# A change to a kernel

A Trainium2 kernel in raw Bass. Each change is traced through the code before it is run; then its result is given, and at the end why.

## The inputs

From the reference program:

~~~python
kernel_name = 'mk_adaln_d1_jaxref_r8_dc63f4'
~~~

The reference program's inputs, by name, type and shape:

~~~text
L0_attn_x: float32 [2, 1024, 128]
L0_attn_Wq: float32 [128, 128]
L0_attn_bq: float32 [128]
L0_attn_Wk: float32 [128, 128]
L0_attn_bk: float32 [128]
L0_attn_Wv: float32 [128, 128]
L0_attn_bv: float32 [128]
L0_attn_Wo: float32 [128, 128]
L0_attn_bo: float32 [128]
L0_ffn_router_w: float32 [128, 16]
L0_ffn_router_b: float32 [16]
L0_ffn_w1: float32 [16, 128, 256]
L0_ffn_b1: float32 [16, 256]
L0_ffn_w2: float32 [16, 256, 128]
L0_ffn_b2: float32 [16, 128]
L0_c: float32 [2, 128]
L0_wmod: float32 [128, 768]
~~~

## The kernel

This version passes the check below. Parts that the changes do not touch are left out, as marked.

~~~python
from contextlib import ExitStack
import concourse.bass as bass
from concourse import mybir
F32 = mybir.dt.float32
F32R = mybir.dt.float32r
BF16 = mybir.dt.bfloat16
ALU = mybir.AluOpType
ACT = mybir.ActivationFunctionType
AX = mybir.AxisListType
P = 128
B, T, C = 2, 1024, 128
H, D = 16, 8
E, I = 16, 256
TOPK = 4
TB = 512
NBLK = B * T // TB
NT = B * T // P
BT = TB // P
HG = 4
NG = H // HG
KT = T // P
NSTEP = NBLK * NG
VW = 32
TERMS = 6
ROWS = D * TERMS
SHIFT = 64
NSHIFT = 2
UNITS = KT * HG
MAXU = HG * BT
RING = 8
NBUF = 3
Q_PART = (0, 0, 0, 1, 1, 2)
K_PART = (0, 1, 2, 0, 1, 0)
ICH = I // P
EPS = 1e-5
LOOPS = (NSTEP - 4) // NBUF
MAX_PLAN = (2, 2, 2, 2, 2, 2, 2, 2)
SHIFT_AT = (3, 5, 6)
MAX_FROM = tuple(sum(MAX_PLAN[:k]) for k in range(KT + 1))
def block_program(nc: bass.Bass, x, wqkT, bqk, wvT, bv, woT, bo, router_w, router_b, w1, b1T, w2, b2,
                  cT, wmod, cos, sin, ident, identb, select, out):
    ctx = ExitStack()
    with ctx:
        def sb(name, shape, dt=F32):
            return ctx.enter_context(nc.sbuf_tensor(name, shape, dt))
        passing = ExitStack()
        projecting = ExitStack()
        def sbp(name, shape, dt=F32):
            return projecting.enter_context(nc.sbuf_tensor(name, shape, dt))
        def sba(name, shape, dt=F32):
            return passing.enter_context(nc.sbuf_tensor(name, shape, dt))
        def psum(name, shape, dt=F32):
            return ctx.enter_context(nc.psum_tensor(name, shape, dt))
        def sem(name):
            return ctx.enter_context(nc.semaphore(name))
        q_rows = nc.dram_tensor("q_rows", [NBLK, H * D, TERMS, TB], BF16, kind="Internal").ap()
        k_rows = nc.dram_tensor("k_rows", [B, H * D, TERMS, T], BF16, kind="Internal").ap()
        x_sb = sb("x_sb", [P, NT, C])
        xn = sb("xn", [P, NT, C])
        id_f = sb("id_f", [P, P])
        id_b = sb("id_b", [P, P], BF16)
        wqk_sb = sb("wqk_sb", [P, 4, C])
        bqk_sb = sb("bqk_sb", [P, 4])
        wv_sb = sb("wv_sb", [P, C])
        bv_sb = sb("bv_sb", [P, C])
# ... lines 66 to 69 left out
        cT_sb = sb("cT_sb", [P, B])
# ... lines 71 to 75 left out
        ones_w = sb("ones_w", [P, P])
        wmod_sb = sb("wmod_sb", [P, 6, C])
        mod = sb("mod", [P, 6, B])
        raw_a = sb("raw_a", [P, B, C])
        sgn = sb("sgn", [P, B, C])
        mag = sb("mag", [P, B, C])
        ga_b = sb("ga_b", [P, B, C])
        gsgn = sb("gsgn", [P, B])
        gmag = sb("gmag", [P, B])
        gb_c = sb("gb_c", [P, B])
# ... lines 86 to 88 left out
        neg_half = sb("neg_half", [P, NT])
# ... lines 90 to 115 left out
        cos_sb = sbp("cos_sb", [P, T])
        sin_sb = sbp("sin_sb", [P, T])
# ... lines 118 to 127 left out
        q_part = sba("q_part", [P, 3, NBLK, TB], BF16)
        k_part = sba("k_part", [P, 3, NBLK, TB], BF16)
        v_all = sba("v_all", [P, NT, H * D])
        Qs = [sba(f"Qs{i}", [P, HG, TB], BF16) for i in range(NBUF)]
        Ks = [sba(f"Ks{i}", [P, HG, T], BF16) for i in range(NBUF)]
        Vs = [sba(f"Vs{i}", [P, KT, HG, VW]) for i in range(NBUF)]
        zrow = sba("zrow", [NSHIFT, HG * TB], BF16)
        prob = sba("prob", [P, RING, TB])
        oT = sba("oT", [P, TB])
        passing.close()
# ... lines 138 to 146 left out
        bank_s = [psum(f"bank_s{i}", [P, TB]) for i in range(2)]
# ... lines 148 to 153 left out
        bank_h = [bank_m[0][:, 0:TB], bank_m[0][:, TB:2 * TB]]
        bank_c = [bank_m[1][:, 0:TB], bank_m[1][:, TB:2 * TB]]
        bank_r = bank_h
        in_consts = sem("in_consts")
        in_x = [sem(f"in_x{b}") for b in range(B)]
        in_rope = sem("in_rope")
        in_late = sem("in_late")
        zeroed = sem("zeroed")
        ones_ok = sem("ones_ok")
        silu_exp = sem("silu_exp")
        silu_step = sem("silu_step")
        silu_wide = sem("silu_wide")
        mod_mm = sem("mod_mm")
        mod_ok = sem("mod_ok")
# ... lines 168 to 184 left out
        rows_out = sem("rows_out")
# ... lines 186 to 240 left out
        N_MOD = 12
        GROUPS = (range(0, NBLK - 1), range(NBLK - 1, NBLK))
        TOP_BASE = (0, 2 * (NBLK - 1) * BT + 8, 2 * NBLK * BT + 16)
        N_CONST, N_LATE, N_ZEROED = 12, 5, 2 * NBUF + 3 + NBUF
        def wait(eng, s, value):
            if isinstance(value, int) and value <= 0:
                return
            eng.wait_ge(s, value)
        def by_steps(eng, first, count, body):
            lone = range(first, first + 2) if first == 0 else range(first + count - 2, first + count)
            rest = [m for m in range(first, first + count) if m not in lone]
            if first == 0:
                for m in lone:
                    body(m, m % NBUF)
            with eng.Fori(0, len(rest) // NBUF) as i:
                for k in range(NBUF):
                    body(i * NBUF + (rest[0] + k), (rest[0] + k) % NBUF)
            if first != 0:
                for m in lone:
                    body(m, m % NBUF)
        def stage(sp, b, m, p):
            wait(sp, score_mm, (m - NBUF + 1) * UNITS)
            heads = bass.ds((m & (NG - 1)) * (HG * D), HG * D)
            sp.dma_start(Qs[p][0:ROWS, :, :], q_rows.rearrange("n r e t -> (n r) e t")[bass.ds(m * (HG * D), HG * D), :, :]
                         .rearrange("(h d) e t -> (d e) h t", h=HG)).then_inc(staged[p], 16)
            sp.dma_start(Ks[p][0:ROWS, :, :], k_rows[b, heads, :, :]
                         .rearrange("(h d) e t -> (d e) h t", h=HG)).then_inc(staged[p], 16)
            sp.dma_start(Qs[p][SHIFT:SHIFT + NSHIFT, :, :],
                         zrow[:, :].rearrange("p (h t) -> p h t", h=HG)).then_inc(staged[p], 16)
        def load_weights(sp, e, p):
            wait(sp, w_lo_ok, e - 1)
            sp.dma_start(w_st[p][:, 0, :],
                         w1[bass.ds(e, 1), :, :].rearrange("e c i -> (e c) i")).then_inc(w_in[p], 16)
            sp.dma_start(w_st[p][:, 1, :].rearrange("p (h c) -> p h c", h=ICH),
                         w2[bass.ds(e, 1), :, :].rearrange("e (h p) c -> p (e h) c", h=ICH)).then_inc(w_in[p], 16)
        def cut_weights(pool, e, p, nth):
            pool.wait_ge(w_in[p], nth * 32)
            wait(pool, y_mm, (e - 1) * NBLK)
            pool.tensor_tensor(w_hi[p][:, :, :], w_st[p][:, :, :],
                               ones_w[:, 0:1].unsqueeze(2).broadcast_to([P, 2, I]), ALU.mult).then_inc(w_hi_ok, 1)
            pool.tensor_tensor(bias[p][:, :], b1_sb[:, bass.ds(e * ICH, ICH)], ones_w[:, 0:ICH],
                               ALU.mult).then_inc(bias_ok, 1)
            pool.wait_ge(w_hi_ok, e + 1)
            pool.tensor_tensor(w_lo[p][:, :, :], w_st[p][:, :, :], w_hi[p][:, :, :].bitcast(F32),
                               ALU.subtract).then_inc(w_lo_ok, 1)
        block = ctx.enter_context(nc.Block())
        @block.sync
        def _(sp):
            x_t = x.rearrange("b (n p) c -> p (b n) c", p=P)
            for b in range(B):
                sp.dma_start(x_sb[:, b * KT:(b + 1) * KT, :], x_t[:, b * KT:(b + 1) * KT, :]).then_inc(in_x[b], 16)
            sp.dma_start(cT_sb[:, :], cT).then_inc(in_consts, 16)
            sp.dma_start(wmod_sb[:, :, :], wmod.rearrange("k (j c) -> k j c", j=6)).then_inc(in_consts, 16)
            sp.dma_start(id_f[:, :], ident).then_inc(in_consts, 16)
            sp.dma_start(id_b[:, :], identb).then_inc(in_consts, 16)
            sp.dma_start(wqk_sb[:, :, :], wqkT.rearrange("j c o -> c j o")).then_inc(in_consts, 16)
            sp.dma_start(bqk_sb[:, :], bqk).then_inc(in_consts, 16)
            sp.dma_start(wv_sb[:, :], wvT).then_inc(in_consts, 16)
            sp.dma_start(wo_sb[:, :], woT).then_inc(in_consts, 16)
            sp.dma_start(bv_sb[:, :], bv.partition_broadcast(P)).then_inc(in_consts, 16)
            sp.dma_start(bo_sb[:, :], bo.partition_broadcast(P)).then_inc(in_consts, 16)
            sp.dma_start(rw_sb[:, :], router_w).then_inc(in_consts, 16)
            sp.dma_start(rb_sb[:, :], router_b.partition_broadcast(P)).then_inc(in_consts, 16)
            sp.dma_start(cos_sb[:, :], cos).then_inc(in_rope, 16)
            sp.dma_start(sin_sb[:, :], sin).then_inc(in_rope, 16)
            sp.dma_start(b1_sb[:, :], b1T).then_inc(in_late, 16)
            for i in range(3):
                sp.dma_start(b2_sb[i * E:(i + 1) * E, :], b2).then_inc(in_late, 16)
            sp.dma_start(select_sb[:, :, :], select.rearrange("k (e m) -> k e m", e=E)).then_inc(in_late, 16)
            for b in range(B):
                sp.wait_ge(part_hi, 4 * (b + 1))
                sp.wait_ge(part_mid, 4 * (b + 1))
                sp.wait_ge(part_lo, 4 * (b + 1))
                for t in range(TERMS):
                    sp.dma_start(k_rows[b, :, t, :].rearrange("p (j t) -> p j t", j=2),
                                 k_part[:, K_PART[t], 2 * b:2 * b + 2, :]).then_inc(rows_out, 16)
                    sp.dma_start(q_rows[2 * b:2 * b + 2, :, t, :].rearrange("j p t -> p j t"),
                                 q_part[:, Q_PART[t], 2 * b:2 * b + 2, :]).then_inc(rows_out, 16)
                sp.wait_ge(rows_out, 16 * 2 * TERMS * (b + 1))
                if b == 0:
                    sp.wait_ge(zeroed, N_ZEROED)
                    sp.wait_ge(ones_ok, NBUF)
                by_steps(sp, b * 2 * NG, 2 * NG, lambda m, p, b=b: stage(sp, b, m, p))
            load_weights(sp, 0, 0)
            load_weights(sp, 1, 1)
            with sp.Fori(1, E // 2) as pair:
                for p in range(2):
                    load_weights(sp, pair * 2 + p, p)
            o_t = out.rearrange("b (n p) c -> p (b n) c", p=P)
            for n in range(NBLK):
                sp.wait_ge(out_ok, n + 1)
                sp.dma_start(o_t[:, n * BT:(n + 1) * BT, :], x1[:, n * BT:(n + 1) * BT, :]).then_inc(stored, 16)
            sp.wait_ge(stored, 16 * NBLK)
        @block.gpsimd
        def _(pool):
            for p in range(NBUF):
                pool.memset(Ks[p][:, :, :].bitcast(F32), 0.0).then_inc(zeroed, 1)
                pool.memset(Qs[p][:, :, :].bitcast(F32), 0.0).then_inc(zeroed, 1)
            pool.memset(zrow[:, :], 0.0).then_inc(zeroed, 1)
            pool.memset(neg_half[:, :], -0.5).then_inc(zeroed, 1)
            pool.memset(ones_w[:, :], 1.0).then_inc(zeroed, 1)
            pool.wait_ge(zeroed, 2 * NBUF + 3)
            for p in range(NBUF):
                pool.memset(Vs[p][:, :, :, :], 0.0).then_inc(zeroed, 1)
            for b in range(B):
                pool.wait_ge(ln_eps, b + 1)
                r = slice(b * KT, (b + 1) * KT)
                pool.tensor_tensor(rstd[:, r], veps[:, r], neg_half[:, r], ALU.pow).then_inc(ln_rstd, 1)
            pool.wait_ge(zeroed, N_ZEROED)
            for p in range(NBUF):
                pool.memset(Vs[p][:, :, :, D:D + 1], 1.0).then_inc(zeroed, 1)
            pool.wait_ge(zeroed, N_ZEROED + NBUF)
            def cut(n, w):
                k = 2 * n + w
                part = (q_part, k_part)[w]
                pool.wait_ge(part_hi, k + 1)
                wait(pool, part_mid, k - 1)
                wait(pool, part_lo, k - 1)
                pool.tensor_tensor(rest[:, w, :], roped[:, w, :], part[:, 0, n, :], ALU.subtract).then_inc(part_rest, 1)
                pool.wait_ge(part_rest, k + 1)
                pool.wait_ge(part_mid, k + 1)
                pool.tensor_tensor(part[:, 2, n, :], rest[:, w, :], part[:, 1, n, :], ALU.subtract).then_inc(part_lo, 1)
            for n in range(NBLK):
                for w in range(2):
                    cut(n, w)
            pool.wait_ge(mod_ok, N_MOD)
            for b in range(B):
                pool.tensor_tensor(wo_g[:, b, :], wo_sb[:, :], ga_b[:, b, :], ALU.mult).then_inc(gate_ok, 1)
                pool.tensor_tensor(bo_g[:, b, :], bo_sb[:, :], ga_b[:, b, :], ALU.mult).then_inc(gate_ok, 1)
            def stage_v(b, m, p):
                wait(pool, pv_mm, (m - NBUF + 1) * KT)
                pool.tensor_copy(Vs[p][:, :, :, 0:D],
                                 v_all[:, b * KT:(b + 1) * KT, bass.ds((m & (NG - 1)) * (HG * D), HG * D)]
                                 .rearrange("p k (h d) -> p k h d", h=HG)).then_inc(v_staged, 1)
            for b in range(B):
                pool.wait_ge(v_ok, 2 * (b + 1))
                if b == 0:
                    pool.wait_ge(gate_ok, 2 * B)
                    for c in range(B):
                        r = slice(c * KT, (c + 1) * KT)
                        pool.tensor_tensor(x_sb[:, r, :], x_sb[:, r, :],
                                           bo_g[:, c, :].unsqueeze(1).broadcast_to([P, KT, C]), ALU.add).then_inc(xbias_ok, 1)
                by_steps(pool, b * 2 * NG, 2 * NG, lambda m, p, b=b: stage_v(b, m, p))
            for gi, blocks in enumerate(GROUPS):
                pool.wait_ge(eps2, gi + 1)
                r = slice(blocks[0] * BT, (blocks[-1] + 1) * BT)
                pool.tensor_tensor(rstd[:, r], veps[:, r], neg_half[:, r], ALU.pow).then_inc(rstd2, 1)
            pool.wait_ge(in_late, 16 * N_LATE)
            cut_weights(pool, 0, 0, 1)
            cut_weights(pool, 1, 1, 1)
            with pool.Fori(1, E // 2) as pair:
                for p in range(2):
                    cut_weights(pool, pair * 2 + p, p, pair + 1)
        @block.scalar
        def _(act):
            act.wait_ge(in_consts, 16 * N_CONST)
            act.activation(silu_e[:, :], cT_sb[:, :], ACT.Exp, scale=-1.0).then_inc(silu_exp, 1)
            def modulate_h(n):
                b = n // 2
                act.wait_ge(xT_mm, n + 1)
                act.activation(hT[:, n * TB:(n + 1) * TB], bank_o[:, :], ACT.Identity,
                               bias=mod[:, 0, b:b + 1], scale=mod[:, 1, b:b + 1]).then_inc(hT_ok, 1)
            def first_parts(n):
                for w in range(2):
                    part = (q_part, k_part)[w]
                    act.wait_ge(rope_sum, 2 * n + w + 1)
                    act.copy(part[:, 0, n, :], roped[:, w, :]).then_inc(part_hi, 1)
                for w in range(2):
                    part = (q_part, k_part)[w]
                    act.wait_ge(part_rest, 2 * n + w + 1)
                    act.copy(part[:, 1, n, :], rest[:, w, :]).then_inc(part_mid, 1)
            act.wait_ge(mod_ok, 3)
            modulate_h(0)
            for n in range(NBLK):
                if n + 1 < NBLK:
                    modulate_h(n + 1)
                first_parts(n)
            def put_shift(m, q, hh):
                act.wait_ge(shift_tr, m * HG + hh + 1)
                act.copy(Qs[q][SHIFT:SHIFT + NSHIFT, hh, :], shift_psum).then_inc(shift_ok, 1)
            def act_step(n, p, first, last):
                for kt in range(KT):
                    wait(act, pv_mm, n * KT + kt - 1)
                    for hh in range(HG):
                        u = kt * HG + hh
# ... lines 426 to 438 left out
            def out_projection(n):
                act.wait_ge(a_tr, n + 1)
                act.copy(attnT[:, n, :], bank_w[n]).then_inc(aT_ok, 1)
# ... lines 442 to 453 left out
            def modulate_h2(n):
                b = n // 2
                act.wait_ge(x2_tr, n + 1)
                act.activation(h2f[:, n, :], bank_w[n], ACT.Identity,
                               bias=mod[:, 3, b:b + 1], scale=mod[:, 4, b:b + 1]).then_inc(h2_ok, 1)
                act.wait_ge(h2_ok, n + 1)
                act.copy(h2_hi[:, n * TB:(n + 1) * TB], h2f[:, n, :]).then_inc(h2hi_ok, 1)
            def route_exp(gi):
                r = slice(GROUPS[gi][0] * BT, (GROUPS[gi][-1] + 1) * BT)
                act.wait_ge(lmax_ok, 2 * (gi + 1))
                act.activation(ext[:, r, 0:E], shifted[:, r, :], ACT.Exp).then_inc(rexp_ok, 1)
            def take_weights(n):
                act.wait_ge(comb_tr, n + 1)
                act.copy(combT[0:3 * E, n * TB:(n + 1) * TB],
                         bank_w[n].bitcast(BF16)[0:3 * E, 0:TB]).then_inc(combT_ok, 1)
# ... lines 469 to 497 left out
            for n in range(NBLK):
                act.wait_ge(y_mm, E * NBLK)
                wait(act, y_tr, n - 1)
                act.activation(yT[:, n % 2, :], bank_y[n], ACT.Copy, scale=gb_c[:, n // 2:n // 2 + 1]).then_inc(yT_ok, 1)
        @block.vector
        def _(dve):
            dve.memset(ext[:, :, :], -1.0).then_inc(ext_init, 1)
            dve.memset(combT[:, :], 0.0).then_inc(pad_init, 1)
            dve.memset(b2_parts[:, :, :], 0.0).then_inc(pad_init, 1)
            for b in range(B):
                dve.wait_ge(in_x[b], 16)
                for t in range(b * KT, (b + 1) * KT):
                    dve.bn_stats(stats[:, t, :], x_sb[:, t, :]).then_inc(ln_stat, 1)
                dve.wait_ge(ln_stat, (b + 1) * KT)
                for t in range(b * KT, (b + 1) * KT):
                    dve.bn_aggr(mv[:, t, :], stats[:, t, :]).then_inc(ln_mv, 1)
                dve.wait_ge(ln_mv, (b + 1) * KT)
                r = slice(b * KT, (b + 1) * KT)
                dve.tensor_scalar(veps[:, r], mv[:, r, 1], EPS, None, ALU.add).then_inc(ln_eps, 1)
            dve.wait_ge(silu_exp, 1)
            dve.tensor_scalar(silu_d[:, :], silu_e[:, :], 1.0, None, ALU.add).then_inc(silu_step, 1)
            dve.wait_ge(silu_step, 1)
            dve.reciprocal(silu_r[:, :], silu_d[:, :]).then_inc(silu_step, 1)
            dve.wait_ge(silu_step, 2)
            dve.tensor_tensor(silu_c[:, :], silu_r[:, :], cT_sb[:, :], ALU.mult).then_inc(silu_step, 1)
            dve.wait_ge(silu_step, 3)
            dve.wait_ge(zeroed, N_ZEROED)
            for p in range(NBUF):
                dve.memset(Ks[p][SHIFT:SHIFT + NSHIFT, :, :], 1.0).then_inc(ones_ok, 1)
            for b in range(B):
                dve.tensor_scalar(silu_w[:, b, :], ones_w[:, :], silu_c[:, b:b + 1], None, ALU.mult).then_inc(silu_wide, 1)
            dve.wait_ge(mod_mm, 1)
            dve.tensor_copy(mod[:, :, :], bank_s[0][:, 0:6 * B].rearrange("p (j b) -> p j b", b=B)).then_inc(mod_ok, 1)
            dve.wait_ge(mod_ok, 1)
            for j in (1, 4):
                dve.tensor_scalar(mod[:, j, :], mod[:, j, :], 1.0, None, ALU.add).then_inc(mod_ok, 1)
            count = 3
            dve.wait_ge(mod_mm, 2)
            dve.tensor_copy(raw_a[:, :, :], bank_s[1][:, 0:B * C].rearrange("p (b c) -> p b c", b=B)).then_inc(mod_ok, 1)
            dve.wait_ge(mod_ok, 4)
            for raw, s2, mg, gate in ((raw_a[:, :, :], sgn[:, :, :], mag[:, :, :], ga_b[:, :, :]),
                                      (mod[:, 5, :], gsgn[:, :], gmag[:, :], gb_c[:, :])):
                base = 4 if gate.shape[-1] == C else 8
                dve.tensor_scalar(s2, raw, 0.0, 2.0, ALU.is_ge, ALU.mult).then_inc(mod_ok, 1)
                dve.scalar_tensor_tensor(out=mg, in0=raw, scalar=-1.0, in1=raw, op0=ALU.mult, op1=ALU.max).then_inc(mod_ok, 1)
                dve.wait_ge(mod_ok, base + 2)
                dve.tensor_scalar(mg, mg, 0.25, None, ALU.max).then_inc(mod_ok, 1)
                dve.wait_ge(mod_ok, base + 3)
                dve.scalar_tensor_tensor(out=gate, in0=s2, scalar=-1.0, in1=mg, op0=ALU.add, op1=ALU.mult).then_inc(mod_ok, 1)
            def normalise(b):
                dve.wait_ge(ln_rstd, b + 1)
                for t in range(b * KT, (b + 1) * KT):
                    dve.tensor_scalar(xn[:, t, :], x_sb[:, t, :], mv[:, t, 0:1], rstd[:, t:t + 1],
                                      ALU.subtract, ALU.mult).then_inc(ln_done, 1)
            def rope(n):
                half = slice((n % 2) * TB, (n % 2 + 1) * TB)
                for w in range(2):
                    k = 2 * n + w
                    wait(dve, rope_sum, k - 1)
                    dve.wait_ge(qk_mm, 2 * k + 1)
                    dve.scalar_tensor_tensor(out=rope_a[:, w, :], in0=bank_m[w][:, 0:TB], scalar=bqk_sb[:, 2 * w:2 * w + 1],
                                             in1=cos_sb[:, half], op0=ALU.add, op1=ALU.mult).then_inc(rope_half, 1)
                    dve.wait_ge(qk_mm, 2 * k + 2)
                    dve.scalar_tensor_tensor(out=rope_b[:, w, :], in0=bank_m[w][:, TB:2 * TB],
                                             scalar=bqk_sb[:, 2 * w + 1:2 * w + 2],
                                             in1=sin_sb[:, half], op0=ALU.add, op1=ALU.mult).then_inc(rope_half, 1)
                    dve.wait_ge(rope_half, 2 * k + 2)
                    wait(dve, part_hi, k - 1)
                    wait(dve, part_rest, k - 1)
                    dve.tensor_tensor(roped[:, w, :], rope_a[:, w, :], rope_b[:, w, :], ALU.add).then_inc(rope_sum, 1)
            def value_bias(n):
                dve.wait_ge(v_mm, n + 1)
                dve.tensor_tensor(v_all[:, n * BT:(n + 1) * BT, :], bank_x[:, :].rearrange("p (t c) -> p t c", t=BT),
                                  bv_sb[:, :].unsqueeze(1).broadcast_to([P, BT, C]), ALU.add).then_inc(v_ok, 1)
            normalise(0)
            dve.wait_ge(in_rope, 32)
            for n in range(NBLK):
                rope(n)
                if n == 0:
                    normalise(1)
                value_bias(n)
            dve.wait_ge(in_late, 16 * N_LATE)
            dve.wait_ge(pad_init, 2)
            rows = slice(0, 3 * E)
# ... lines 582 to 602 left out
            def divide(n, where):
                dve.wait_ge(o_tr, n + 1)
                wait(dve, attn_ok, n)
                o4 = bank_x[:, :].rearrange("p (t h w) -> p t h w", t=BT, h=HG)
                dve.reciprocal(rden[:, :].rearrange("p (t h) -> p t h", t=BT), o4[:, :, :, D]).then_inc(rden_ok, 1)
                dve.wait_ge(rden_ok, n + 1)
                dve.tensor_tensor(where, o4[:, :, :, 0:D],
                                  rden[:, :].rearrange("p (t h) -> p t h", t=BT).unsqueeze(3).broadcast_to([P, BT, HG, D]),
                                  ALU.mult).then_inc(attn_ok, 1)
            attn_g = attn[:, :, :].rearrange("p (n t) c -> p n t c", n=NBLK)
            def attn_at(n):
                return attn_g[:, bass.ds((n & (NSTEP - NG)) >> 2, 1), :, bass.ds((n & (NG - 1)) * (HG * D), HG * D)]\
                    .rearrange("p n t (h d) -> p (n t) h d", h=HG)
            def dve_step(n, p, first, last):
                for r in range(MAXU):
                    if not last:
                        maxima(n + 1, (p + 1) % NBUF, r)
                    if r == 4 and not first:
                        divide(n - 1, attn_at(n - 1))
# ... lines 622 to 648 left out
            def normalise2(gi):
                dve.wait_ge(rstd2, gi + 1)
                for t in range(GROUPS[gi][0] * BT, (GROUPS[gi][-1] + 1) * BT):
                    dve.tensor_scalar(xn[:, t, :], x1[:, t, :], mv[:, t, 0:1], rstd[:, t:t + 1],
                                      ALU.subtract, ALU.mult).then_inc(xn2, 1)
            def low_half(n):
                dve.wait_ge(h2hi_ok, n + 1)
                cols = slice(n * TB, (n + 1) * TB)
                dve.tensor_tensor(h2_lo[:, cols], h2f[:, n, :], h2_hi[:, cols].bitcast(F32), ALU.subtract).then_inc(h2lo_ok, 1)
            def route(gi):
# ... lines 659 to 661 left out
                for n in GROUPS[gi]:
                    b = slice(n * BT, (n + 1) * BT)
                    dve.wait_ge(route_mm, n + 1)
                    dve.tensor_tensor(logit[:, b, :], bank_w[n][:, 0:BT * E].rearrange("p (t e) -> p t e", t=BT),
                                      rb_sb[:, :].unsqueeze(1).broadcast_to([P, BT, E]), ALU.add).then_inc(logit_ok, 1)
                dve.wait_ge(logit_ok, GROUPS[gi][-1] + 1)
                dve.tensor_reduce(neg_lmax[:, r], logit[:, r, :], AX.X, ALU.max, negate=True).then_inc(lmax_ok, 1)
                dve.wait_ge(lmax_ok, 2 * gi + 1)
                dve.tensor_tensor(shifted[:, r, :], logit[:, r, :],
                                  neg_lmax[:, r].unsqueeze(2).broadcast_to([P, count, E]), ALU.add).then_inc(lmax_ok, 1)
                base = TOP_BASE[gi]
                dve.wait_ge(rexp_ok, gi + 1)
# ... lines 674 to 726 left out
            for n in range(NBLK):
                dve.wait_ge(y_tr, n + 1)
                r = slice(n * BT, (n + 1) * BT)
                dve.tensor_tensor(x1[:, r, :], bank_r[n % 2].rearrange("p (t c) -> p t c", t=BT), x1[:, r, :],
                                  ALU.add).then_inc(out_ok, 1)
        @block.tensor
        def _(pe):
            pe.wait_ge(in_consts, 16 * N_CONST)
            pe.wait_ge(silu_step, 3)
            for j in range(6):
                mm = pe.matmul(bank_s[0][:, j * B:(j + 1) * B], wmod_sb[:, j, :], silu_c[:, :], start=True, stop=True)
            mm.then_inc(mod_mm, 1)
            pe.wait_ge(silu_wide, B)
            for b in range(B):
                mm = pe.matmul(bank_s[1][:, b * C:(b + 1) * C], silu_w[:, b, :], wmod_sb[:, 2, :], start=True, stop=True)
            mm.then_inc(mod_mm, 1)
            def transpose_x(n):
                pe.wait_ge(ln_done, (n + 1) * BT)
                wait(pe, hT_ok, n)
                for t in range(BT):
                    mm = pe.transpose(bank_o[:, t * P:(t + 1) * P], xn[:, n * BT + t, :], id_f[:, :])
                mm.then_inc(xT_mm, 1)
            def project(n):
                cols = slice(n * TB, (n + 1) * TB)
                pe.wait_ge(hT_ok, n + 1)
                for w in range(2):
                    for j in range(2):
                        wait(pe, rope_half, 4 * (n - 1) + 2 * w + j + 1)
                        pe.matmul(bank_m[w][:, j * TB:(j + 1) * TB], wqk_sb[:, 2 * w + j, :], hT[:, cols],
                                  start=True, stop=True).then_inc(qk_mm, 1)
                wait(pe, v_ok, n)
                for t in range(BT):
                    tok = n * TB + t * P
                    mm = pe.matmul(bank_x[:, t * C:(t + 1) * C], hT[:, tok:tok + P], wv_sb[:, :], start=True, stop=True)
                mm.then_inc(v_mm, 1)
            transpose_x(0)
            for n in range(NBLK):
                if n + 1 < NBLK:
                    transpose_x(n + 1)
                project(n)
            def max_unit(m, q, r):
                hh, t = r // BT, r % BT
                wait(pe, max_ok, m * MAXU + r - 1)
                for half in range(2):
                    mm = pe.matmul(bank_m[r % 2][:, half * TB:(half + 1) * TB], Qs[q][:, hh, t * P:(t + 1) * P],
                                   Ks[q][:, hh, half * TB:(half + 1) * TB], start=True, stop=True)
                mm.then_inc(max_mm, 1)
            def turn_shift(m, q, hh):
                pe.wait_ge(shift_lo, m * HG + hh + 1)
                wait(pe, shift_ok, m * HG + hh)
                for t in range(BT):
                    mm = pe.transpose(shift_psum[:, t * P:(t + 1) * P], shift_parts[q][:, hh * BT + t, :], id_b[:, :])
                mm.then_inc(shift_tr, 1)
            def scores(n, p, kt, hh):
                u = kt * HG + hh
                wait(pe, exp_ok, n * UNITS + u - 1)
                if kt == 0:
                    pe.wait_ge(shift_ok, n * HG + hh + 1)
                pe.matmul(bank_s[u % 2][:, :], Ks[p][:, hh, kt * P:(kt + 1) * P], Qs[p][:, hh, :],
                          start=True, stop=True).then_inc(score_mm, 1)
            def products(n, p, kt):
                pe.wait_ge(exp_ok, n * UNITS + (kt + 1) * HG)
                if kt == 0:
                    pe.wait_ge(v_staged, n + 1)
                    wait(pe, oT_ok, n)
                for hh in range(HG):
                    mm = pe.matmul(bank_o[hh * VW:(hh + 1) * VW, :], Vs[p][:, kt, hh, :],
                                   prob[:, (kt * HG + hh) % RING, :], start=(kt == 0), stop=(kt == KT - 1))
                mm.then_inc(pv_mm, 1)
            def turn_sums(n):
                pe.wait_ge(oT_ok, n + 1)
                wait(pe, attn_ok, n)
                for t in range(BT):
                    mm = pe.transpose(bank_x[:, t * P:(t + 1) * P], oT[:, t * P:(t + 1) * P], id_f[:, :])
                mm.then_inc(o_tr, 1)
            def turn_attention(n):
                for t in range(BT):
                    mm = pe.transpose(bank_w[n][:, t * P:(t + 1) * P], attn[:, n * BT + t, :], id_f[:, :])
                mm.then_inc(a_tr, 1)
            def out_product(n):
                pe.wait_ge(gate_ok, 2 * B)
                pe.wait_ge(aT_ok, n + 1)
                for t in range(BT):
                    mm = pe.matmul(bank_w[n][:, t * C:(t + 1) * C], attnT[:, n, t * P:(t + 1) * P], wo_g[:, n // 2, :],
                                   start=True, stop=True)
                mm.then_inc(wo_mm, 1)
            def turn_normalised(n):
                pe.wait_ge(xn2, (n + 1) * BT)
                for t in range(BT):
                    mm = pe.transpose(bank_w[n][:, t * P:(t + 1) * P], xn[:, n * BT + t, :], id_f[:, :])
                mm.then_inc(x2_tr, 1)
            def router(n):
                pe.wait_ge(h2_ok, n + 1)
                for t in range(BT):
                    mm = pe.matmul(bank_w[n][:, t * E:(t + 1) * E], h2f[:, n, t * P:(t + 1) * P], rw_sb[:, :],
                                   start=True, stop=True)
                mm.then_inc(route_mm, 1)
            def turn_weights(n):
                pe.wait_ge(top_ok, TOP_BASE[1 if n in GROUPS[0] else 2])
                for t in range(BT):
                    mm = pe.transpose(bank_w[n].bitcast(BF16)[0:3 * E, t * P:(t + 1) * P],
                                      comb_parts[:, n * BT + t, :, :].rearrange("p a e -> p (a e)"), id_b[:, :])
                mm.then_inc(comb_tr, 1)
            def pe_step(n, p, turn, first, last):
                m, q = n + 1, (p + 1) % NBUF
                for kt in range(KT):
# ... lines 833 to 839 left out
                    if kt == 0 and not first:
                        turn_shift(n, p, HG - 1)
                    scores(n, p, kt, 2)
                    if kt > 0:
                        products(n, p, kt - 1)
                    elif not first:
                        products(n - 1, (p - 1) % NBUF, KT - 1)
                    if len(units) > 1:
                        max_unit(m, q, units.pop(0))
                    scores(n, p, kt, 3)
                    for r in units:
                        max_unit(m, q, r)
                    if kt == 1 and not first:
# ... lines 853 to 865 left out
            pe.wait_ge(v_ok, NBLK)
            pe.wait_ge(hT_ok, NBLK)
            pe.wait_ge(mod_ok, N_MOD)
            pe.wait_ge(staged[0], 48)
            for r in range(MAXU):
                max_unit(0, 0, r)
                if r % BT == BT - 1 and r > BT:
# ... lines 873 to 915 left out
            def expert_sum(s, k):
                n, p, q = k % NBLK, k // NBLK, k % 2
                for c in range(ICH):
                    part = slice(c * C, (c + 1) * C)
                    pe.wait_ge(ghi_ok, s * ICH + c + 1)
                    pe.matmul(bank_y[n], w_hi[p][:, 1, part], g_hi[:, q, c, :], start=False, stop=False, skip_group_check=True)
                    pe.matmul(bank_y[n], w_lo[p][:, 1, part], g_hi[:, q, c, :], start=False, stop=False, skip_group_check=True)
                    pe.wait_ge(glo_ok, s * ICH + c + 1)
                    mm = pe.matmul(bank_y[n], w_hi[p][:, 1, part], g_lo[:, q, c, :], start=False, stop=True, skip_group_check=True)
                mm.then_inc(y_mm, 1)
            LAST = 2 * NBLK - 1
# ... lines 927 to 942 left out
def kernel(L0_attn_x, L0_attn_Wq, L0_attn_bq, L0_attn_Wk, L0_attn_bk, L0_attn_Wv, L0_attn_bv, L0_attn_Wo, L0_attn_bo,
# ... lines 944 to 951 left out
    cos = np.tile(np.cos(angle).T, (2 * H, 1)).astype(f32)
    sin = np.tile(np.concatenate([-np.sin(angle).T, np.sin(angle).T]), (H, 1)).astype(f32)
# ... lines 954 to 983 left out
    for name, a in arrays.items():
        a = np.ascontiguousarray(a)
        feeds[f"in_{name}"] = a
        args.append(nc.dram_tensor(f"in_{name}", a.shape, mybir.dt.from_np(a.dtype), kind="ExternalInput").ap())
    args.append(nc.dram_tensor("out_dram", (B, T, C), F32, kind="ExternalOutput").ap())
# ... lines 989 to 992 left out
~~~

## The check

Each version is built for the chip and then run in the instruction-level simulator with its race detector on. The run must end, and the outputs must be finite and agree with the reference within bounds. A version can fail by a data race, a semaphore race, a deadlock, NaN or inf, wrong values, a read of memory that it has not written, or a refusal by the build. The simulator fills memory that was never written with NaN and refuses most reads of bytes that still belong to an earlier tile.

## Change 1, to the kernel above

~~~diff
--- before.py
+++ after.py
@@ -29,8 +29,8 @@
 MAXU = HG * BT
 RING = 8
 NBUF = 3
-Q_PART = (0, 0, 0, 1, 1, 2)
-K_PART = (0, 1, 2, 0, 1, 0)
+Q_ROWS = (slice(0, 5, 2), slice(1, 4, 2), slice(5, 6))
+K_ROWS = (slice(3, 6), slice(0, 2), slice(2, 3))
 ICH = I // P
 EPS = 1e-5
 LOOPS = (NSTEP - 4) // NBUF
@@ -131,6 +131,7 @@
         Qs = [sba(f"Qs{i}", [P, HG, TB], BF16) for i in range(NBUF)]
         Ks = [sba(f"Ks{i}", [P, HG, T], BF16) for i in range(NBUF)]
         Vs = [sba(f"Vs{i}", [P, KT, HG, VW]) for i in range(NBUF)]
+        ones_row = sba("ones_row", [NSHIFT, T], BF16)
         zrow = sba("zrow", [NSHIFT, HG * TB], BF16)
         prob = sba("prob", [P, RING, TB])
         oT = sba("oT", [P, TB])
@@ -154,12 +155,16 @@
         bank_h = [bank_m[0][:, 0:TB], bank_m[0][:, TB:2 * TB]]
         bank_c = [bank_m[1][:, 0:TB], bank_m[1][:, TB:2 * TB]]
         bank_r = bank_h
+        in_mod = sem("in_mod")
+        in_proj = sem("in_proj")
         in_consts = sem("in_consts")
         in_x = [sem(f"in_x{b}") for b in range(B)]
         in_rope = sem("in_rope")
         in_late = sem("in_late")
         zeroed = sem("zeroed")
+        const_ok = sem("const_ok")
         ones_ok = sem("ones_ok")
+        vones_ok = sem("vones_ok")
         silu_exp = sem("silu_exp")
         silu_step = sem("silu_step")
         silu_wide = sem("silu_wide")
@@ -241,16 +246,18 @@
         N_MOD = 12
         GROUPS = (range(0, NBLK - 1), range(NBLK - 1, NBLK))
         TOP_BASE = (0, 2 * (NBLK - 1) * BT + 8, 2 * NBLK * BT + 16)
-        N_CONST, N_LATE, N_ZEROED = 12, 5, 2 * NBUF + 3 + NBUF
+        N_MODIN, N_PROJ, N_CONST, N_LATE = 2, 5, 5, 5
+        N_ZEROED = 3 * NBUF + 2
         def wait(eng, s, value):
             if isinstance(value, int) and value <= 0:
                 return
             eng.wait_ge(s, value)
-        def by_steps(eng, first, count, body):
+        N_STORES = 3 * (1 + 2)
+        def by_steps(eng, first, count, body, begun=False):
             lone = range(first, first + 2) if first == 0 else range(first + count - 2, first + count)
             rest = [m for m in range(first, first + count) if m not in lone]
             if first == 0:
-                for m in lone:
+                for m in lone[begun:]:
                     body(m, m % NBUF)
             with eng.Fori(0, len(rest) // NBUF) as i:
                 for k in range(NBUF):
@@ -287,22 +294,26 @@
         @block.sync
         def _(sp):
             x_t = x.rearrange("b (n p) c -> p (b n) c", p=P)
-            for b in range(B):
-                sp.dma_start(x_sb[:, b * KT:(b + 1) * KT, :], x_t[:, b * KT:(b + 1) * KT, :]).then_inc(in_x[b], 16)
-            sp.dma_start(cT_sb[:, :], cT).then_inc(in_consts, 16)
-            sp.dma_start(wmod_sb[:, :, :], wmod.rearrange("k (j c) -> k j c", j=6)).then_inc(in_consts, 16)
-            sp.dma_start(id_f[:, :], ident).then_inc(in_consts, 16)
+            sp.dma_start(x_sb[:, 0:KT, :], x_t[:, 0:KT, :]).then_inc(in_x[0], 16)
+            sp.dma_start(cT_sb[:, :], cT).then_inc(in_mod, 16)
+            sp.dma_start(wmod_sb[:, :, :], wmod.rearrange("k (j c) -> k j c", j=6)).then_inc(in_mod, 16)
+            sp.dma_start(id_f[:, :], ident).then_inc(in_proj, 16)
+            sp.dma_start(wqk_sb[:, :, :], wqkT.rearrange("j c o -> c j o")).then_inc(in_proj, 16)
+            sp.dma_start(bqk_sb[:, :], bqk).then_inc(in_proj, 16)
+            sp.dma_start(cos_sb[:, :], cos).then_inc(in_rope, 16)
+            sp.dma_start(sin_sb[:, :], sin).then_inc(in_rope, 16)
+            sp.dma_start(wv_sb[:, :], wvT).then_inc(in_proj, 16)
+            sp.dma_start(bv_sb[:, :], bv.partition_broadcast(P)).then_inc(in_proj, 16)
+            sp.dma_start(x_sb[:, KT:2 * KT, :], x_t[:, KT:2 * KT, :]).then_inc(in_x[1], 16)
             sp.dma_start(id_b[:, :], identb).then_inc(in_consts, 16)
-            sp.dma_start(wqk_sb[:, :, :], wqkT.rearrange("j c o -> c j o")).then_inc(in_consts, 16)
-            sp.dma_start(bqk_sb[:, :], bqk).then_inc(in_consts, 16)
-            sp.dma_start(wv_sb[:, :], wvT).then_inc(in_consts, 16)
             sp.dma_start(wo_sb[:, :], woT).then_inc(in_consts, 16)
-            sp.dma_start(bv_sb[:, :], bv.partition_broadcast(P)).then_inc(in_consts, 16)
             sp.dma_start(bo_sb[:, :], bo.partition_broadcast(P)).then_inc(in_consts, 16)
             sp.dma_start(rw_sb[:, :], router_w).then_inc(in_consts, 16)
             sp.dma_start(rb_sb[:, :], router_b.partition_broadcast(P)).then_inc(in_consts, 16)
-            sp.dma_start(cos_sb[:, :], cos).then_inc(in_rope, 16)
-            sp.dma_start(sin_sb[:, :], sin).then_inc(in_rope, 16)
+            sp.wait_ge(zeroed, N_ZEROED)
+            for p in range(NBUF):
+                for hh in range(HG):
+                    sp.dma_start(Ks[p][SHIFT:SHIFT + NSHIFT, hh, :], ones_row[:, :]).then_inc(ones_ok, 16)
             sp.dma_start(b1_sb[:, :], b1T).then_inc(in_late, 16)
             for i in range(3):
                 sp.dma_start(b2_sb[i * E:(i + 1) * E, :], b2).then_inc(in_late, 16)
@@ -311,16 +322,23 @@
                 sp.wait_ge(part_hi, 4 * (b + 1))
                 sp.wait_ge(part_mid, 4 * (b + 1))
                 sp.wait_ge(part_lo, 4 * (b + 1))
-                for t in range(TERMS):
-                    sp.dma_start(k_rows[b, :, t, :].rearrange("p (j t) -> p j t", j=2),
-                                 k_part[:, K_PART[t], 2 * b:2 * b + 2, :]).then_inc(rows_out, 16)
-                    sp.dma_start(q_rows[2 * b:2 * b + 2, :, t, :].rearrange("j p t -> p j t"),
-                                 q_part[:, Q_PART[t], 2 * b:2 * b + 2, :]).then_inc(rows_out, 16)
-                sp.wait_ge(rows_out, 16 * 2 * TERMS * (b + 1))
-                if b == 0:
-                    sp.wait_ge(zeroed, N_ZEROED)
-                    sp.wait_ge(ones_ok, NBUF)
-                by_steps(sp, b * 2 * NG, 2 * NG, lambda m, p, b=b: stage(sp, b, m, p))
+                for heads in ((slice(0, HG * D), slice(HG * D, H * D)) if b == 0 else (slice(0, H * D),)):
+                    for part in range(3):
+                        terms = len(range(TERMS)[K_ROWS[part]])
+                        sp.dma_start(k_rows[b, heads, K_ROWS[part], :],
+                                     k_part[heads, part, 2 * b:2 * b + 2, :].rearrange("p j t -> p (j t)")
+                                     .unsqueeze(1).broadcast_to([heads.stop - heads.start, terms, T])).then_inc(rows_out, 16)
+                        terms = len(range(TERMS)[Q_ROWS[part]])
+                        for j in range(2):
+                            sp.dma_start(q_rows[2 * b + j, heads, Q_ROWS[part], :],
+                                         q_part[heads, part, 2 * b + j, :]
+                                         .unsqueeze(1).broadcast_to([heads.stop - heads.start, terms, TB])).then_inc(rows_out, 16)
+                    if b == 0 and heads.start == 0:
+                        sp.wait_ge(rows_out, 16 * N_STORES)
+                        sp.wait_ge(ones_ok, 16 * NBUF * HG)
+                        stage(sp, 0, 0, 0)
+                sp.wait_ge(rows_out, 16 * N_STORES * (b + 2))
+                by_steps(sp, b * 2 * NG, 2 * NG, lambda m, p, b=b: stage(sp, b, m, p), b == 0)
             load_weights(sp, 0, 0)
             load_weights(sp, 1, 1)
             with sp.Fori(1, E // 2) as pair:
@@ -333,23 +351,27 @@
             sp.wait_ge(stored, 16 * NBLK)
         @block.gpsimd
         def _(pool):
-            for p in range(NBUF):
-                pool.memset(Ks[p][:, :, :].bitcast(F32), 0.0).then_inc(zeroed, 1)
-                pool.memset(Qs[p][:, :, :].bitcast(F32), 0.0).then_inc(zeroed, 1)
+            pool.memset(neg_half[:, :], -0.5).then_inc(const_ok, 1)
+            pool.memset(ones_w[:, :], 1.0).then_inc(const_ok, 1)
             pool.memset(zrow[:, :], 0.0).then_inc(zeroed, 1)
-            pool.memset(neg_half[:, :], -0.5).then_inc(zeroed, 1)
-            pool.memset(ones_w[:, :], 1.0).then_inc(zeroed, 1)
-            pool.wait_ge(zeroed, 2 * NBUF + 3)
-            for p in range(NBUF):
-                pool.memset(Vs[p][:, :, :, :], 0.0).then_inc(zeroed, 1)
+            pool.memset(ones_row[:, :], 1.0).then_inc(zeroed, 1)
+            pool.memset(Ks[0][:, :, :].bitcast(F32), 0.0).then_inc(zeroed, 1)
+            pool.memset(Qs[0][:, :, :].bitcast(F32), 0.0).then_inc(zeroed, 1)
+            pool.wait_ge(const_ok, 2)
             for b in range(B):
                 pool.wait_ge(ln_eps, b + 1)
                 r = slice(b * KT, (b + 1) * KT)
                 pool.tensor_tensor(rstd[:, r], veps[:, r], neg_half[:, r], ALU.pow).then_inc(ln_rstd, 1)
+                if b == 0:
+                    for p in range(1, NBUF):
+                        pool.memset(Ks[p][:, :, :].bitcast(F32), 0.0).then_inc(zeroed, 1)
+                        pool.memset(Qs[p][:, :, :].bitcast(F32), 0.0).then_inc(zeroed, 1)
+                    for p in range(NBUF):
+                        pool.memset(Vs[p][:, :, :, :], 0.0).then_inc(zeroed, 1)
             pool.wait_ge(zeroed, N_ZEROED)
             for p in range(NBUF):
-                pool.memset(Vs[p][:, :, :, D:D + 1], 1.0).then_inc(zeroed, 1)
-            pool.wait_ge(zeroed, N_ZEROED + NBUF)
+                pool.memset(Vs[p][:, :, :, D:D + 1], 1.0).then_inc(vones_ok, 1)
+            pool.wait_ge(vones_ok, NBUF)
             def cut(n, w):
                 k = 2 * n + w
                 part = (q_part, k_part)[w]
@@ -364,6 +386,7 @@
                 for w in range(2):
                     cut(n, w)
             pool.wait_ge(mod_ok, N_MOD)
+            pool.wait_ge(in_consts, 16 * N_CONST)
             for b in range(B):
                 pool.tensor_tensor(wo_g[:, b, :], wo_sb[:, :], ga_b[:, b, :], ALU.mult).then_inc(gate_ok, 1)
                 pool.tensor_tensor(bo_g[:, b, :], bo_sb[:, :], ga_b[:, b, :], ALU.mult).then_inc(gate_ok, 1)
@@ -393,7 +416,7 @@
                     cut_weights(pool, pair * 2 + p, p, pair + 1)
         @block.scalar
         def _(act):
-            act.wait_ge(in_consts, 16 * N_CONST)
+            act.wait_ge(in_mod, 16 * N_MODIN)
             act.activation(silu_e[:, :], cT_sb[:, :], ACT.Exp, scale=-1.0).then_inc(silu_exp, 1)
             def modulate_h(n):
                 b = n // 2
@@ -410,11 +433,11 @@
                     act.wait_ge(part_rest, 2 * n + w + 1)
                     act.copy(part[:, 1, n, :], rest[:, w, :]).then_inc(part_mid, 1)
             act.wait_ge(mod_ok, 3)
-            modulate_h(0)
-            for n in range(NBLK):
-                if n + 1 < NBLK:
-                    modulate_h(n + 1)
-                first_parts(n)
+            for b in range(B):
+                for n in (2 * b, 2 * b + 1):
+                    modulate_h(n)
+                for n in (2 * b, 2 * b + 1):
+                    first_parts(n)
             def put_shift(m, q, hh):
                 act.wait_ge(shift_tr, m * HG + hh + 1)
                 act.copy(Qs[q][SHIFT:SHIFT + NSHIFT, hh, :], shift_psum).then_inc(shift_ok, 1)
@@ -504,7 +527,7 @@
             dve.memset(ext[:, :, :], -1.0).then_inc(ext_init, 1)
             dve.memset(combT[:, :], 0.0).then_inc(pad_init, 1)
             dve.memset(b2_parts[:, :, :], 0.0).then_inc(pad_init, 1)
-            for b in range(B):
+            def statistics(b):
                 dve.wait_ge(in_x[b], 16)
                 for t in range(b * KT, (b + 1) * KT):
                     dve.bn_stats(stats[:, t, :], x_sb[:, t, :]).then_inc(ln_stat, 1)
@@ -514,6 +537,7 @@
                 dve.wait_ge(ln_mv, (b + 1) * KT)
                 r = slice(b * KT, (b + 1) * KT)
                 dve.tensor_scalar(veps[:, r], mv[:, r, 1], EPS, None, ALU.add).then_inc(ln_eps, 1)
+            statistics(0)
             dve.wait_ge(silu_exp, 1)
             dve.tensor_scalar(silu_d[:, :], silu_e[:, :], 1.0, None, ALU.add).then_inc(silu_step, 1)
             dve.wait_ge(silu_step, 1)
@@ -521,9 +545,7 @@
             dve.wait_ge(silu_step, 2)
             dve.tensor_tensor(silu_c[:, :], silu_r[:, :], cT_sb[:, :], ALU.mult).then_inc(silu_step, 1)
             dve.wait_ge(silu_step, 3)
-            dve.wait_ge(zeroed, N_ZEROED)
-            for p in range(NBUF):
-                dve.memset(Ks[p][SHIFT:SHIFT + NSHIFT, :, :], 1.0).then_inc(ones_ok, 1)
+            dve.wait_ge(const_ok, 2)
             for b in range(B):
                 dve.tensor_scalar(silu_w[:, b, :], ones_w[:, :], silu_c[:, b:b + 1], None, ALU.mult).then_inc(silu_wide, 1)
             dve.wait_ge(mod_mm, 1)
@@ -531,19 +553,18 @@
             dve.wait_ge(mod_ok, 1)
             for j in (1, 4):
                 dve.tensor_scalar(mod[:, j, :], mod[:, j, :], 1.0, None, ALU.add).then_inc(mod_ok, 1)
-            count = 3
-            dve.wait_ge(mod_mm, 2)
-            dve.tensor_copy(raw_a[:, :, :], bank_s[1][:, 0:B * C].rearrange("p (b c) -> p b c", b=B)).then_inc(mod_ok, 1)
-            dve.wait_ge(mod_ok, 4)
-            for raw, s2, mg, gate in ((raw_a[:, :, :], sgn[:, :, :], mag[:, :, :], ga_b[:, :, :]),
-                                      (mod[:, 5, :], gsgn[:, :], gmag[:, :], gb_c[:, :])):
-                base = 4 if gate.shape[-1] == C else 8
-                dve.tensor_scalar(s2, raw, 0.0, 2.0, ALU.is_ge, ALU.mult).then_inc(mod_ok, 1)
-                dve.scalar_tensor_tensor(out=mg, in0=raw, scalar=-1.0, in1=raw, op0=ALU.mult, op1=ALU.max).then_inc(mod_ok, 1)
-                dve.wait_ge(mod_ok, base + 2)
-                dve.tensor_scalar(mg, mg, 0.25, None, ALU.max).then_inc(mod_ok, 1)
-                dve.wait_ge(mod_ok, base + 3)
-                dve.scalar_tensor_tensor(out=gate, in0=s2, scalar=-1.0, in1=mg, op0=ALU.add, op1=ALU.mult).then_inc(mod_ok, 1)
+            def gates():
+                dve.wait_ge(mod_mm, 2)
+                dve.tensor_copy(raw_a[:, :, :], bank_s[1][:, 0:B * C].rearrange("p (b c) -> p b c", b=B)).then_inc(mod_ok, 1)
+                dve.wait_ge(mod_ok, 4)
+                for base, raw, s2, mg, gate in ((4, raw_a[:, :, :], sgn[:, :, :], mag[:, :, :], ga_b[:, :, :]),
+                                                (8, mod[:, 5, :], gsgn[:, :], gmag[:, :], gb_c[:, :])):
+                    dve.tensor_scalar(s2, raw, 0.0, 2.0, ALU.is_ge, ALU.mult).then_inc(mod_ok, 1)
+                    dve.scalar_tensor_tensor(out=mg, in0=raw, scalar=-1.0, in1=raw, op0=ALU.mult, op1=ALU.max).then_inc(mod_ok, 1)
+                    dve.wait_ge(mod_ok, base + 2)
+                    dve.tensor_scalar(mg, mg, 0.25, None, ALU.max).then_inc(mod_ok, 1)
+                    dve.wait_ge(mod_ok, base + 3)
+                    dve.scalar_tensor_tensor(out=gate, in0=s2, scalar=-1.0, in1=mg, op0=ALU.add, op1=ALU.mult).then_inc(mod_ok, 1)
             def normalise(b):
                 dve.wait_ge(ln_rstd, b + 1)
                 for t in range(b * KT, (b + 1) * KT):
@@ -569,13 +590,20 @@
                 dve.wait_ge(v_mm, n + 1)
                 dve.tensor_tensor(v_all[:, n * BT:(n + 1) * BT, :], bank_x[:, :].rearrange("p (t c) -> p t c", t=BT),
                                   bv_sb[:, :].unsqueeze(1).broadcast_to([P, BT, C]), ALU.add).then_inc(v_ok, 1)
+            statistics(1)
             normalise(0)
+            dve.wait_ge(in_proj, 16 * N_PROJ)
             dve.wait_ge(in_rope, 32)
-            for n in range(NBLK):
-                rope(n)
-                if n == 0:
-                    normalise(1)
-                value_bias(n)
+            rope(0)
+            rope(1)
+            value_bias(0)
+            value_bias(1)
+            normalise(1)
+            rope(2)
+            rope(3)
+            value_bias(2)
+            value_bias(3)
+            gates()
             dve.wait_ge(in_late, 16 * N_LATE)
             dve.wait_ge(pad_init, 2)
             rows = slice(0, 3 * E)
@@ -662,6 +690,7 @@
                 for n in GROUPS[gi]:
                     b = slice(n * BT, (n + 1) * BT)
                     dve.wait_ge(route_mm, n + 1)
+                    dve.wait_ge(in_consts, 16 * N_CONST)
                     dve.tensor_tensor(logit[:, b, :], bank_w[n][:, 0:BT * E].rearrange("p (t e) -> p t e", t=BT),
                                       rb_sb[:, :].unsqueeze(1).broadcast_to([P, BT, E]), ALU.add).then_inc(logit_ok, 1)
                 dve.wait_ge(logit_ok, GROUPS[gi][-1] + 1)
@@ -731,7 +760,7 @@
                                   ALU.add).then_inc(out_ok, 1)
         @block.tensor
         def _(pe):
-            pe.wait_ge(in_consts, 16 * N_CONST)
+            pe.wait_ge(in_mod, 16 * N_MODIN)
             pe.wait_ge(silu_step, 3)
             for j in range(6):
                 mm = pe.matmul(bank_s[0][:, j * B:(j + 1) * B], wmod_sb[:, j, :], silu_c[:, :], start=True, stop=True)
@@ -754,16 +783,20 @@
                         wait(pe, rope_half, 4 * (n - 1) + 2 * w + j + 1)
                         pe.matmul(bank_m[w][:, j * TB:(j + 1) * TB], wqk_sb[:, 2 * w + j, :], hT[:, cols],
                                   start=True, stop=True).then_inc(qk_mm, 1)
+            def project_v(n):
                 wait(pe, v_ok, n)
                 for t in range(BT):
                     tok = n * TB + t * P
                     mm = pe.matmul(bank_x[:, t * C:(t + 1) * C], hT[:, tok:tok + P], wv_sb[:, :], start=True, stop=True)
                 mm.then_inc(v_mm, 1)
-            transpose_x(0)
-            for n in range(NBLK):
-                if n + 1 < NBLK:
-                    transpose_x(n + 1)
-                project(n)
+            pe.wait_ge(in_proj, 16 * N_PROJ)
+            for b in range(B):
+                transpose_x(2 * b)
+                transpose_x(2 * b + 1)
+                project(2 * b)
+                project(2 * b + 1)
+                project_v(2 * b)
+                project_v(2 * b + 1)
             def max_unit(m, q, r):
                 hh, t = r // BT, r % BT
                 wait(pe, max_ok, m * MAXU + r - 1)
@@ -840,13 +873,16 @@
                     if kt == 0 and not first:
                         turn_shift(n, p, HG - 1)
                     scores(n, p, kt, 2)
+                    if last:
+                        scores(n, p, kt, 3)
                     if kt > 0:
                         products(n, p, kt - 1)
                     elif not first:
                         products(n - 1, (p - 1) % NBUF, KT - 1)
                     if len(units) > 1:
                         max_unit(m, q, units.pop(0))
-                    scores(n, p, kt, 3)
+                    if not last:
+                        scores(n, p, kt, 3)
                     for r in units:
                         max_unit(m, q, r)
                     if kt == 1 and not first:
@@ -866,6 +902,7 @@
             pe.wait_ge(v_ok, NBLK)
             pe.wait_ge(hT_ok, NBLK)
             pe.wait_ge(mod_ok, N_MOD)
+            pe.wait_ge(in_consts, 16 * N_CONST)
             pe.wait_ge(staged[0], 48)
             for r in range(MAXU):
                 max_unit(0, 0, r)
~~~

### Trace

**Step 1, hunks in order.**
- `Q_PART`/`K_PART` become `Q_ROWS`/`K_ROWS`, slices of the six terms.
- `ones_row` [2, 1024] BF16 is added among the `sba` buffers.
- New semaphores: `in_mod`, `in_proj`, `const_ok`, `vones_ok`.
- `N_CONST` 12→5, `N_ZEROED` 12→11, `N_STORES` 9; `by_steps` takes `begun`.
- sync: loads reordered; the ones rows of `Ks` are written by DMA; stores are grouped by part with step-0 sources; step 0 is staged early.
- gpsimd: memsets reordered, some after the first `pow`; an `in_consts` wait added.
- scalar: `in_mod`, and a per-batch order.
- vector: `statistics(b)`, `gates()` late, per-batch order, waits on `in_proj` and `in_consts`.
- tensor: `project_v` split off, per-batch order, `scores(…, 3)` earlier in the last step, an `in_consts` wait.

**Step 2, do the term pairs survive?** Old pairs (q,k): 00, 01, 02, 10, 11, 20. New q rows: part 0 at 0,2,4; part 1 at 1,3; part 2 at 5. New k rows: part 1 at 0,1; part 2 at 2; part 0 at 3,4,5. Rows 0..5 give 01, 11, 02, 10, 00, 20. This is the same set in another order, and every row is written once on each side.

**Step 3, store shapes.** For b=0 `heads` is 0:32, then 32:128, since `HG * D` = 32. The k destination is [32, terms, 1024]; the source is `k_part[heads, part, 0:2, :]` flattened to 1024 with a step-0 middle dim. Terms are 3, 2, 1. For q, `slice(0, 5, 2)` has length 3 and `slice(1, 4, 2)` has length 2, matching `terms` under NumPy-like slicing. The Trainium skill lets a DMA source repeat, and forbids only a destination named twice. Partitions remain in dim 0.

**Step 4, store counts.** Each group has 3·(1+2)=9 stores. After 0:32 the wait is 144, with exactly nine issued. After 32:128 it is 16·9·2=288 (18 stores); after b=1, 432 (27). No later DMA can fill an earlier count.

**Step 5, can the early `stage(sp, 0, 0, 0)` read unwritten rows?** It reads `bass.ds(0, 32)` of `q_rows` and heads 0:32 of `k_rows[0]`, all covered by the 144 wait. The following stores write heads 32:128, disjoint DRAM bytes. `lone[True:]` is range(1, 2), so step 0 is not staged twice; rest is 2..7, two trips of three. For b=1 first=8, so `begun` is not used. `staged[0]` gets 48 once for step 0.

**Step 6, zeros and ones.** `zeroed` counts `zrow`, `ones_row`, three `Ks`, three `Qs` and three `Vs` = 11 = 3·3+2. sync waits for 11 before twelve DMAs `Ks[p][SHIFT:SHIFT + NSHIFT, hh, :]` from `ones_row`, each [2, 1024]. `ones_ok` reaches 192 = 16·3·4, waited before the first stage. PE reads `Ks` after `staged`, so the ones rows are ordered transitively. The `Vs` ones follow `zeroed` 11. `neg_half` and `ones_w` are covered by `const_ok` 2 on Pool and DVE. `ones_row` adds 2 KiB; the total cannot be formed from the printed lines.

**Step 7, does the new zeroed wait stop sync in a cycle?** The last memsets follow `ln_eps` 1, which needs `in_x[0]`, the first DMA. `in_x[1]`, `in_proj`, `in_rope`, `in_mod` and `in_consts` are all issued before sync waits. Only `in_late` is behind, and its readers come after `gates()`. No cycle.

**Step 8, load coverage.** `in_mod`: cT, wmod = 2. `in_proj`: id_f, wqk, bqk, wv, bv = 5. `in_consts`: id_b, wo, bo, rw, rb = 5. PE reads `wmod_sb` after `in_mod`, and `id_f`, `wqk_sb`, `wv_sb` after `in_proj`. DVE reads `cT_sb` after `silu_exp`, whose producer waited `in_mod`; `bqk_sb`, `bv_sb` after `in_proj`; `rb_sb` after the added wait. Pool waits before `wo_sb`/`bo_sb`, PE before `id_b`/`rw_sb`.

**Step 9, projection order, first batch.** PE: transpose 0; transpose 1 after `hT_ok` 1; project 0; project 1, which waits `rope_half` 1..4. DVE `rope(0)` needs `qk_mm` 1..4, already issued. `rope(1)` at k=3 needs `part_hi` 2 and `part_rest` 2. ACT has passed `modulate_h(1)` on `xT_mm` 2 and makes both hi parts; Pool has passed `ln_eps` 2, because `statistics(1)` precedes `normalise(0)`. `cut(0, 0)` raises `part_rest` to 1, ACT raises `part_mid` to 1, and `cut(0, 1)` follows. `project_v(1)` waits `v_ok` 1 from `value_bias(0)`, and `bank_x` is then free. No cycle.

**Step 10, second batch.** `transpose_x(2)` waits `ln_done` 12 and `hT_ok` 2; `normalise(1)` comes after `value_bias(1)`, which needs only `v_mm` 2. `transpose_x(3)` waits `hT_ok` 3; ACT gets there after `first_parts(1)`, whose cuts need only earlier ropes. `rope(3)` at k=7 needs `part_rest` 6. All satisfiable.

**Step 11, does Pool overwrite `x_sb` while `normalise(1)` reads it?** The guard `v_ok` 2 now precedes `normalise(1)`, so it alone no longer suffices. But Pool first ran `cut(3, 1)`, which waited `part_hi` 8; that follows `rope_sum` 8, `qk_mm` 16, `hT_ok` 4, `xT_mm` 4 and `ln_done` 16. The read is ordered by that chain, and `mod_ok` 12 confirms it.

**Step 12, late gates.** `mod_ok` goes 3, 4, then 5–8 and 9–12; the waits at 6, 7, 10, 11 match. `bank_s[1]` is read in `gates()`; PE touches `bank_s` again only after `mod_ok` 12. The removed `count = 3` is also a name used in `route`, part of whose lines are left out; 3 could not fit its 12-tile group, so that name must be set there.

**Step 13, last step's scores.** `scores(n, p, kt, 3)` waits `exp_ok` n·32+kt·4+2. ACT at kt needs `pv_mm` n·8+kt−1, products through kt−2, issued in the previous trip. So moving ahead of `products(kt−1)` closes no printed cycle. At kt=0 it also precedes `products(n−1, 7)` and needs `shift_ok` n·4+4; `turn_shift` precedes it. Whether ACT waits for that product before unit 1 lies in the left-out part of `act_step`, so it stays open. `score_mm` order is unchanged.

**Step 14, weighing.** No printed line produces a fault. The riskiest new access is Pool's `x_sb` update against the later `normalise(1)`, closed by `pool.wait_ge(part_hi, k + 1)` in `cut(3, 1)`. The remaining doubts are the kt=0 order in the last step and the overlaid memory that is not printed. The forecast is a pass.

Verdict before the run: it passes the check (chance of passing: 77 in 100).

### Result

The version passed the check.

## Why change 1 passed

A near version deadlocked:

~~~text
DeadlockException: Deadlock detected!
simulate(): machine quiescent with 38 timeline(s) still parked — deadlock:
  core 0 I-1925: parked on SemWait { wait: SyncWait { sync_type: semaphore, id: 128, ant_name: Some("part_rest"), wait_mode: sem_ge_imm, wait_value: Some(1), wait_reg: None }, receive_overhead_ns: 7 }
  core 0 I-3240: parked on SemWait { wait: SyncWait { sync_type: semaphore, id: 132, ant_name: Some("v_ok"), wait_mode: sem_ge_imm, wait_value: Some(1), wait_reg: None }, receive_overhead_ns: 29 }
[cut]
~~~

From that version to this one:

~~~diff
--- before.py
+++ after.py
@@ -591,4 +591,5 @@
                 dve.tensor_tensor(v_all[:, n * BT:(n + 1) * BT, :], bank_x[:, :].rearrange("p (t c) -> p t c", t=BT),
                                   bv_sb[:, :].unsqueeze(1).broadcast_to([P, BT, C]), ALU.add).then_inc(v_ok, 1)
+            statistics(1)
             normalise(0)
             dve.wait_ge(in_proj, 16 * N_PROJ)
@@ -596,5 +597,4 @@
             rope(0)
             rope(1)
-            statistics(1)
             value_bias(0)
             value_bias(1)
~~~

The placement of `statistics(1)` in the vector stream is what could most easily have broken. Pool's loop over `b` runs `pool.wait_ge(ln_eps, b + 1)` for both batches before any `cut`. `cut(0, 0)`, the first increment of `part_rest`, therefore needs `ln_eps` 2, which only `statistics(1)` supplies.

On DVE, `rope(1)` starts at k=2 and must pass `wait(dve, part_rest, k - 1)`, that is `part_rest` 1. With `statistics(1)` ahead of `normalise(0)` and the ropes, `ln_eps` 2 arrives first and the chain runs.

In the near version `statistics(1)` stood after `rope(1)`. DVE then waits for Pool's `part_rest` 1, Pool waits for `ln_eps` 2, and that increment lies behind `rope(1)` on DVE. The message's `part_rest` wait for 1 fits this. ACT's `first_parts(0)` waits for the same value, so I-1925 is DVE or ACT; the message does not name the engine. The `v_ok` wait for 1 is likely PE in `project_v(1)`, because `value_bias(0)` comes after `rope(1)`.

The rule comes from the code: an instruction behind a wait in one stream cannot supply what that wait depends on.

On a chip. No chip run of this version is shown, and a pass in the simulator leaves that open.

The trace in hindsight. The forecast was right. Step 9 decided it: "Pool has passed `ln_eps` 2, because `statistics(1)` precedes `normalise(0)`" is the exact order that the near version lacks. It quoted k=3 with `part_rest` 2; the k=2 wait for 1 is met earlier and has the same support.

The recount holds: `zeroed` 11, `ones_ok` 192, stores 144, 288 and 432, and `mod_ok` waits at 6, 7, 10 and 11.

Step 12 inferred that `count` is set in left-out lines of `route`, and step 13 left the kt=0 order open because part of `act_step` is not printed. The pass settles both for the simulator, along with the overlaid memory doubted in step 14.

To carry over. When per-batch work is moved within one engine's stream, check each wait it now stands behind: follow that wait through the other engines' in-order loops, and see whether it needs an increment from the moved work itself.
